# Prologue of the raw Bass adaLN + FFN kernel: conditioning load moved to another queue, warm-up matmuls added, first transpose hoisted, and the expert-mix aggregation and its evacuation reordered

A Trainium2 kernel in raw Bass, reviewed for correctness before it was run.

## The reference

~~~python
import numpy as np
import jax
import jax.numpy as jnp
def _softmax(x, axis=-1):
    return jax.nn.softmax(x, axis=axis)
def _gelu(x):
    return jax.nn.gelu(x, approximate=True)
def _silu(x):
    return jax.nn.silu(x)
def _sigmoid(x):
    return jax.nn.sigmoid(x)
def _layernorm(x, axis=-1, eps=1e-05):
    m = jnp.mean(x, axis=axis, keepdims=True)
    v = jnp.var(x, axis=axis, keepdims=True)
    return (x - m) / jnp.sqrt(v + eps)
def _scatter_add(tgt, idx, src, axis=0):
    return tgt.at[idx].add(src)
def _segment_sum(src, seg, n):
    return jax.ops.segment_sum(src, seg, n)
kernel_name = 'mk_adaln_ffn_d1_seqx_r4_d0a503'
def setup_inputs(seed: int=0):
    np.random.seed(seed)
    _w = jnp.asarray
    def _rec_inputs():
        import jax
        import jax.numpy as jnp
        _rk = jax.random.key(seed)
        x = -0.000125 + 0.9999 * jax.random.normal(jax.random.fold_in(_rk, 1), (32, 64, 1024), jnp.float32)
        _lenS = 64 - jax.random.randint(jax.random.fold_in(_rk, 7), (32,), 0, max(1, 64 // 4) + 1, jnp.int32)
        _lenS2 = 64 - jax.random.randint(jax.random.fold_in(_rk, 8), (32,), 0, max(1, 64 // 4) + 1, jnp.int32)
        cond_128 = 0.0061147 + 1.02565 * jax.random.normal(jax.random.fold_in(_rk, 11), (32, 128), jnp.float32)
        return (x, cond_128)
    x, cond_128 = _rec_inputs()
    def _L0_cond_setup():
        import jax, jax.numpy as jnp
        import numpy as np
        K = 8
        T = 1.0
        D_EMBD = 128
        IN_C = 64
        OUT_C = 64
        BS = 32
        H = 1024
        HID = 128
        key = jax.random.key(seed)
        ks = jax.random.split(key, 10)
        s = lambda fan_in: 1.0 / np.sqrt(fan_in)
        return {'x': jax.random.normal(ks[0], (BS, IN_C, H), dtype=jnp.float32), 'embedding': jax.random.normal(ks[1], (BS, D_EMBD), dtype=jnp.float32), 'W0': jax.random.normal(ks[2], (D_EMBD, HID), dtype=jnp.float32) * s(D_EMBD), 'b0': jnp.zeros((HID,), dtype=jnp.float32), 'W1': jax.random.normal(ks[3], (HID, HID), dtype=jnp.float32) * s(HID), 'b1': jnp.zeros((HID,), dtype=jnp.float32), 'W2': jax.random.normal(ks[4], (HID, K), dtype=jnp.float32) * s(HID), 'b2': jnp.zeros((K,), dtype=jnp.float32), 'weight': jax.random.normal(ks[5], (K, OUT_C, IN_C, 1), dtype=jnp.float32) * s(IN_C), 'bias_k': jax.random.normal(ks[6], (K, OUT_C), dtype=jnp.float32) * 0.1}
    _L0_cond_all = _L0_cond_setup()
    _L0_cond_in = {k: v for k, v in _L0_cond_all.items() if k in ('W0', 'b0', 'W1', 'b1', 'W2', 'b2', 'weight', 'bias_k')}
    del _L0_cond_all
    def _L0_ffn_setup():
        import jax, jax.numpy as jnp
        import numpy as np
        B, L, H, Dh, M = (4, 512, 16, 64, 256)
        D = H * Dh
        key = jax.random.key(seed)
        kx, ku, kd, kp = jax.random.split(key, 4)
        x = jax.random.normal(kx, (B, L, D), dtype=jnp.float32)
        up = jax.random.normal(ku, (H, Dh, M), dtype=jnp.float32)
        down = jax.random.normal(kd, (H, M, Dh), dtype=jnp.float32)
        perm = jax.random.permutation(kp, D)
        return {'x': x, 'up': up, 'down': down, 'perm': perm}
    _L0_ffn_all = _L0_ffn_setup()
    _L0_ffn_in = {k: v for k, v in _L0_ffn_all.items() if k in ('up', 'down', 'perm')}
    del _L0_ffn_all
    return {'x': x, 'cond_128': cond_128, 'L0_cond_W0': _L0_cond_in['W0'], 'L0_cond_b0': _L0_cond_in['b0'], 'L0_cond_W1': _L0_cond_in['W1'], 'L0_cond_b1': _L0_cond_in['b1'], 'L0_cond_W2': _L0_cond_in['W2'], 'L0_cond_b2': _L0_cond_in['b2'], 'L0_cond_weight': _L0_cond_in['weight'], 'L0_cond_bias_k': _L0_cond_in['bias_k'], 'L0_ffn_up': _L0_ffn_in['up'], 'L0_ffn_down': _L0_ffn_in['down'], 'L0_ffn_perm': _L0_ffn_in['perm']}
def reference(x, cond_128, L0_cond_W0, L0_cond_b0, L0_cond_W1, L0_cond_b1, L0_cond_W2, L0_cond_b2, L0_cond_weight, L0_cond_bias_k, L0_ffn_up, L0_ffn_down, L0_ffn_perm):
    import jax
    import jax.numpy as jnp
    def _L0_cond_ref(x, embedding, W0, b0, W1, b1, W2, b2, weight, bias_k):
        import jax, jax.numpy as jnp
        import numpy as np
        K = 8
        T = 1.0
        D_EMBD = 128
        IN_C = 64
        OUT_C = 64
        BS = 32
        H = 1024
        HID = 128
        h = jax.nn.gelu(embedding @ W0 + b0, approximate=False)
        h = jax.nn.gelu(h @ W1 + b1, approximate=False)
        att = jax.nn.softmax((h @ W2 + b2) / T, axis=-1)
        agg_w = jnp.einsum('bk,koi->boi', att, weight[..., 0])
        agg_b = att @ bias_k
        out = jnp.einsum('boi,bih->boh', agg_w, x) + agg_b[:, :, None]
        return out
    def _L0_ffn_ref(x, up, down, perm):
        import jax, jax.numpy as jnp
        import numpy as np
        B, L, H, Dh, M = (4, 512, 16, 64, 256)
        D = H * Dh
        b, l, Dm = x.shape
        h, d = (up.shape[0], up.shape[1])
        unperm = jnp.argsort(perm)
        t = x.reshape(b * l, Dm)
        t = t[:, perm]
        t = t.reshape(b * l, h, d)
        t = jnp.einsum('bhd,hdm->bhm', t, up)
        t = jax.nn.gelu(t, approximate=False)
        t = jnp.einsum('bhm,hmd->bhd', t, down)
        t = t.reshape(b * l, h * d)
        t = t[:, unperm]
        out = t.reshape(b, l, Dm)
        return out
    x = x + _L0_ffn_ref(_L0_cond_ref(x, cond_128, L0_cond_W0, L0_cond_b0, L0_cond_W1, L0_cond_b1, L0_cond_W2, L0_cond_b2, L0_cond_weight, L0_cond_bias_k), L0_ffn_up, L0_ffn_down, L0_ffn_perm)
    return x
_drawn_inputs = setup_inputs
def setup_inputs(seed=0):
    import zlib
    import numpy as np
    out = dict(_drawn_inputs(seed))
    spreads = {'L0_cond_b0': (0.0, 0.1), 'L0_cond_b1': (0.0, 0.1), 'L0_cond_b2': (0.0, 0.1)}
    factors = {}
    for name, (base, spread) in spreads.items():
        noise = np.random.default_rng([zlib.crc32(name.encode()), seed]).standard_normal(out[name].shape)
        drawn = base * np.exp(spread * noise) if base else spread * noise
        out[name] = jnp.asarray(drawn.astype(out[name].dtype))
    for name, factor in factors.items():
        out[name] = (out[name] * factor).astype(out[name].dtype)
    return out
~~~

## The kernel before

This version passed the check below.

~~~python
import concourse.bass as bass
from concourse import mybir
from contextlib import ExitStack
B, CH, D = 32, 64, 1024
H, DH, M = 16, 64, 256
E_IN, HID, K = 128, 128, 8
P = 128
TOK = B * CH
TW = 512
QT = TOK // TW
CHUNKS = D // P
TILES = CHUNKS * QT
BQ = B // QT
PAIRS = BQ // 2
HEADS = P // DH
MC = M // P
RING = 2 * QT
LAG = 2
OB = CH // 16
ROWS = D * QT
C_EMB = 0
C_W0 = C_EMB + B
C_B0 = C_W0 + HID
C_FIRST = C_B0 + 1
C_W1 = C_FIRST
C_B1 = C_W1 + HID
C_W2 = C_B1 + 1
C_B2 = C_W2 + K
C_ID = C_B2 + K
C_SEL = C_ID + P
C_BK = C_SEL + 16
C_COND = C_BK + CH
C_WK = C_COND
C_ALL = C_WK + OB * P
def adaln_ffn(nc, xt, perm, packed, up_l, down_l, out):
    f32, f32r, i32 = mybir.dt.float32, mybir.dt.float32r, mybir.dt.int32
    ALU, ACT, AX = mybir.AluOpType, mybir.ActivationFunctionType, mybir.AxisListType
    ctx = ExitStack()
    with ctx:
        def sb(name, shape, dt=f32):
            return ctx.enter_context(nc.sbuf_tensor(name, shape, dt))
        def sem(name):
            return ctx.enter_context(nc.semaphore(name))
        cond = sb("cond", [P, C_ALL])
        h1 = sb("h1", [P, B])
        h2 = sb("h2", [P, B])
        logits = sb("logits", [B, K])
        top = sb("top", [B, 1])
        neg_top = sb("neg_top", [B, 1])
        expd = sb("expd", [B, K])
        warm = sb("warm", [B, 1])
        total = sb("total", [B, 1])
        inv_total = sb("inv_total", [B, 1])
        att_rep = sb("att_rep", [B, K, 16])
        att_sel = sb("att_sel", [P, B, 16])
        att_t = sb("att_t", [P, B])
        mix_b_row = sb("mix_b_row", [B, CH])
        mix_w = sb("mix_w", [P, B // 2, 2, CH])
        mix_b = sb("mix_b", [P, TOK])
        bias_dram = nc.dram_tensor("bias_dram", (TOK,), f32, kind="Internal").ap()
        perm_sb = sb("perm_sb", [P, CHUNKS], i32)
        idx_all = sb("idx_all", [P, CHUNKS, QT], i32)
        idx = sb("idx", [P, RING], i32)
        g = sb("g", [P, RING, TW])
        xp = sb("xp", [P, 2, TW])
        t = sb("t", [P, 2, TW])
        ts = sb("ts", [P, 2, HEADS, TW], f32r)
        hid = sb("hid", [P, 2, MC, HEADS, TW])
        up_raw = sb("up_raw", [P, 2, HEADS, M])
        up_hi = sb("up_hi", [P, 2, HEADS, M], f32r)
        up_lo = sb("up_lo", [P, 2, HEADS, M], f32r)
        dn = sb("dn", [P, 2, HEADS, MC, DH])
        ps = ctx.enter_context(nc.psum_tensor("ps", [P, 8, TW], f32))
        HB, XB, TB, YB = 0, 4, 5, 6
        s_perm, s_first, s_cond, s_experts = sem("s_perm"), sem("s_first"), sem("s_cond"), sem("s_experts")
        s_idx_all, s_idx, s_passed = sem("s_idx_all"), sem("s_idx"), sem("s_passed")
        s_zero = sem("s_zero")
        s_cmm, s_cact, s_cdve = sem("s_cmm"), sem("s_cact"), sem("s_cdve")
        s_sel = sem("s_sel")
        s_att_t, s_aggb, s_bias_row, s_bias_out = sem("s_att_t"), sem("s_aggb"), sem("s_bias_row"), sem("s_bias_out")
        s_aggw, s_mixw = sem("s_aggw"), sem("s_mixw")
        s_mixb = [sem(f"s_mixb{q}") for q in range(QT)]
        s_gathered = [sem(f"s_gathered{r}") for r in range(RING)]
        s_scattered = [sem(f"s_scattered{r}") for r in range(RING)]
        s_up = [sem(f"s_up{r}") for r in range(2)]
        s_dn = [sem(f"s_dn{r}") for r in range(2)]
        s_up_hi, s_up_split = sem("s_up_hi"), sem("s_up_split")
        s_trans, s_xp = sem("s_trans"), sem("s_xp")
        s_mix, s_t = sem("s_mix"), sem("s_t")
        s_hi, s_lo = sem("s_hi"), sem("s_lo")
        s_upped, s_gelu = sem("s_upped"), sem("s_gelu")
        s_down, s_final = sem("s_down"), sem("s_final")
        def steps(eng, step):
            for r in range(-2, 3):
                step(0, r)
            with eng.Fori(0, TILES - 2 * RING + 1, RING) as base:
                for r in range(3, RING + 3):
                    step(base, r)
            for r in range(3, RING + 1):
                step(TILES - RING, r)
        def exists(base, r):
            return not isinstance(base, int) or 0 <= base + r < TILES
        def first(base, r):
            return r if isinstance(base, int) and base == 0 else None
        AB = [YB + 1, HB + 1, HB + 2, HB + 3]
        agg_w = [ps[:, bank, :].rearrange("p (n a h o) -> p n a h o", n=OB, h=2, o=16) for bank in AB]
        block = ctx.enter_context(nc.Block())
        @block.sync
        def _(sp):
            sp.dma_start(perm_sb[:, :], perm).then_inc(s_perm, 16)
            def load(up_row, down_row, r):
                for half in range(2):
                    sp.dma_start(up_raw[half * DH:(half + 1) * DH, r, :, :].rearrange("p e m -> p (e m)"),
                                 up_l[bass.ds(up_row, DH), :]).then_inc(s_up[r], 16)
                sp.dma_start(dn[:, r, :, :, :].rearrange("p e c d -> p (e c d)"),
                             down_l[bass.ds(down_row, P), :]).then_inc(s_dn[r], 16)
            sp.dma_start(cond[:, C_COND:C_ALL], packed[:, C_COND:C_ALL]).then_inc(s_experts, 16)
            load(0, 0, 0)
            sp.wait_ge(s_bias_row, 1)
            sp.dma_start(bias_dram.rearrange("(b o) -> b o", o=CH), mix_b_row[:, :]).then_inc(s_bias_out, 16)
            sp.wait_ge(s_bias_out, 16)
            for q in range(QT):
                sp.dma_start(mix_b[:, q * TW:(q + 1) * TW],
                             bias_dram[q * TW:(q + 1) * TW].rearrange("(a n) -> a n", a=1).broadcast_to((P, TW))
                             ).then_inc(s_mixb[q], 16)
            load(DH, P, 1)
            with sp.Fori(2, CHUNKS - 1, 2) as chunk:
                for r in range(2):
                    sp.wait_ge(s_down, (chunk + (r - 1)) * QT)
                    load((chunk + r) * DH, (chunk + r) * P, r)
        @block.gpsimd
        def _(pool):
            nc.gpsimd.memset(mix_w[:, :, :, :], 0.0).then_inc(s_zero, 1)
            pool.wait_ge(s_idx_all, QT)
            nc.gpsimd.tensor_copy(idx[:, :], idx_all[:, 0:2, :].rearrange("p c q -> p (c q)")).then_inc(s_idx, 1)
            pool.wait_ge(s_idx, 1)
            def gather(r):
                pool.indirect_dma_start(out=g[:, r, :], out_offset=None, in_=xt,
                                        in_offset=bass.IndirectOffsetOnAxis(ap=idx[:, r:r + 1], axis=0),
                                        ).then_inc(s_gathered[r], 16)
            def split(base, c):
                r = c % 2
                pool.wait_ge(s_up[r], (base + c - r) * 16 + 32)
                if not isinstance(base, int) or base + c >= 2:
                    pool.wait_ge(s_upped, (base + (c - 1)) * QT * MC)
                    pool.sem_inc(s_passed, 1)
                nc.gpsimd.tensor_copy(up_hi[:, r, :, :], up_raw[:, r, :, :]).then_inc(s_up_hi, 1)
                pool.wait_ge(s_up_hi, base + c + 1)
                nc.gpsimd.tensor_tensor(up_lo[:, r, :, :], up_raw[:, r, :, :], up_hi[:, r, :, :].bitcast(f32),
                                        ALU.subtract).then_inc(s_up_split, 1)
            for r in range(RING):
                gather(r)
                if r == 3:
                    split(0, 0)
            split(0, 1)
            def scatter(base, r):
                slot = r % RING
                pool.wait_ge(s_final, base + r + 1)
                pool.sem_inc(s_passed, 1)
                pool.indirect_dma_start(out=out,
                                        out_offset=bass.IndirectOffsetOnAxis(ap=idx[:, slot:slot + 1], axis=0),
                                        in_=g[:, slot, :], in_offset=None).then_inc(s_scattered[slot], 16)
            def refill(base, r):
                pool.wait_ge(s_scattered[r], base * (16 // RING) + 16)
                nc.gpsimd.tensor_copy(idx[:, r:r + 1], idx_flat[:, bass.ds(base + (RING + r), 1)]).then_inc(s_idx, 1)
                pool.wait_ge(s_idx, base + (r + 2))
                pool.sem_inc(s_passed, 1)
                gather(r)
            idx_flat = idx_all[:, :, :].rearrange("p c q -> p (c q)")
            for r in range(LAG):
                scatter(0, r)
            with pool.Fori(0, TILES - 2 * RING + 1, RING) as base:
                for r in range(RING):
                    scatter(base, r + LAG)
                    refill(base, r)
                    if r % QT == 2:
                        split(base // QT, 2 + r // QT)
            for r in range(LAG, RING):
                scatter(TILES - RING, r)
            for r in range(RING):
                pool.wait_ge(s_scattered[r], (TILES // RING) * 16)
        @block.scalar
        def _(act):
            b0, b1 = cond[:, C_B0:C_B0 + 1], cond[:, C_B1:C_B1 + 1]
            act.dma_start(cond[:, 0:C_FIRST], packed[:, 0:C_FIRST]).then_inc(s_first, 16)
            act.dma_start(cond[:, C_FIRST:C_COND], packed[:, C_FIRST:C_COND]).then_inc(s_cond, 16)
            act.wait_ge(s_cmm, 1)
            nc.scalar.activation(h1[:, :], ps[:, HB, 0:B], ACT.Gelu, bias=b0).then_inc(s_cact, 1)
            act.wait_ge(s_cmm, 2)
            nc.scalar.activation(h2[:, :], ps[:, HB, 64:64 + B], ACT.Gelu, bias=b1).then_inc(s_cact, 1)
            act.wait_ge(s_cdve, 2)
            nc.scalar.activation(expd[:, :], logits[:, :], ACT.Exp, bias=neg_top[:, :],
                                 accum_out=total[:, :]).then_inc(s_cact, 1)
            nc.scalar.activation(warm[:, :], neg_top[:, :], ACT.Gelu)
            act.wait_ge(s_aggb, 1)
            nc.scalar.activation(mix_b_row[:, :], ps[0:B, YB, 0:CH], ACT.Copy).then_inc(s_bias_row, 1)
            def take_mix(q):
                if q == 0:
                    act.wait_ge(s_zero, 1)
                act.wait_ge(s_aggw, q + 1)
                nc.scalar.activation(mix_w[DH:P, q * PAIRS:(q + 1) * PAIRS, 1, :].rearrange("p a (n o) -> p n a o", n=OB),
                                     agg_w[q][DH:P, :, :, 1, :], ACT.Copy).then_inc(s_mixw, 1)
            def hi(base, r, e):
                if not exists(base, r):
                    return
                act.wait_ge(s_t, base + r + 1)
                if not isinstance(base, int) or base + r >= 2:
                    act.wait_ge(s_upped, (base + (r - 1)) * MC)
                rows = slice(e * DH, (e + 1) * DH)
                nc.scalar.activation(ts[rows, r % 2, e, :], t[rows, r % 2, :], ACT.Copy).then_inc(s_hi, 1)
            def gelu(base, r, c):
                if not exists(base, r):
                    return
                act.wait_ge(s_upped, (base + r) * MC + c + 1)
                if not isinstance(base, int) or base + r >= 2:
                    act.wait_ge(s_down, (base + (r - 1)))
                nc.scalar.activation(hid[:, r % 2, c, :, :], ps[:, HB + 2 * c:HB + 2 * c + 2, :],
                                     ACT.Gelu).then_inc(s_gelu, 1)
            def step(base, r):
                if first(base, r) == -1:
                    take_mix(0)
                    take_mix(1)
                hi(base, r + 1, 0)
                hi(base, r + 1, 1)
                if first(base, r) == -1:
                    take_mix(2)
                    take_mix(3)
                gelu(base, r, 0)
                gelu(base, r, 1)
            steps(act, step)
        @block.vector
        def _(dve):
            dve.wait_ge(s_perm, 16)
            for q in range(QT):
                nc.vector.tensor_scalar(idx_all[:, :, q], perm_sb[:, :], QT, q, ALU.mult, ALU.add).then_inc(s_idx_all, 1)
            dve.wait_ge(s_cmm, 3)
            nc.vector.tensor_tensor(logits[:, :], ps[0:B, HB, 128:128 + K], cond[0:B, C_B2:C_B2 + K],
                                    ALU.add).then_inc(s_cdve, 1)
            dve.wait_ge(s_cdve, 1)
            nc.vector.tensor_reduce(neg_top[:, :], logits[:, :], AX.X, ALU.max, negate=True).then_inc(s_cdve, 1)
            dve.wait_ge(s_cact, 3)
            nc.vector.reciprocal(inv_total[:, :], total[:, :]).then_inc(s_cdve, 1)
            dve.wait_ge(s_cdve, 3)
            nc.vector.tensor_scalar(att_rep[:, :, :], expd[:, :].rearrange("p (k a) -> p k a", a=1).broadcast_to((B, K, 16)),
                                    inv_total[:, :], None, ALU.mult).then_inc(s_cdve, 1)
            dve.wait_ge(s_cmm, 4)
            def select(q):
                nc.vector.tensor_tensor(att_sel[:, q * BQ:(q + 1) * BQ, :],
                                        ps[:, HB, 192 + q * BQ:192 + (q + 1) * BQ].rearrange("p (b a) -> p b a", a=1).broadcast_to((P, BQ, 16)),
                                        cond[:, C_SEL:C_SEL + 16].rearrange("p (a o) -> p a o", a=1).broadcast_to((P, BQ, 16)),
                                        ALU.mult).then_inc(s_sel, 1)
            def take_mix(q):
                if q == 0:
                    dve.wait_ge(s_zero, 1)
                dve.wait_ge(s_aggw, q + 1)
                nc.vector.tensor_copy(mix_w[0:DH, q * PAIRS:(q + 1) * PAIRS, 0, :].rearrange("p a (n o) -> p n a o", n=OB),
                                      agg_w[q][0:DH, :, :, 0, :]).then_inc(s_mixw, 1)
            def take_xp(base, r):
                if not exists(base, r):
                    return
                dve.wait_ge(s_trans, base + r + 1)
                if not isinstance(base, int) or base + r >= 2:
                    dve.wait_ge(s_mix, base + (r - 1))
                nc.vector.tensor_copy(xp[:, r % 2, :], ps[:, XB, :]).then_inc(s_xp, 1)
            def take_t(base, r):
                if not exists(base, r):
                    return
                q = r % QT
                if isinstance(base, int) and base + r < QT:
                    dve.wait_ge(s_mixb[r], 16)
                dve.wait_ge(s_mix, base + r + 1)
                if not isinstance(base, int) or base + r >= 2:
                    dve.wait_ge(s_hi, (base + (r - 1)) * HEADS)
                nc.vector.tensor_tensor(t[:, r % 2, :], ps[:, TB, :],
                                        mix_b[:, q * TW:(q + 1) * TW],
                                        ALU.add).then_inc(s_t, 1)
            def lo(base, r, e):
                if not exists(base, r):
                    return
                dve.wait_ge(s_hi, (base + r) * HEADS + e + 1)
                rows = slice(e * DH, (e + 1) * DH)
                other = slice((1 - e) * DH, (2 - e) * DH)
                nc.vector.tensor_tensor(ts[other, r % 2, e, :], t[rows, r % 2, :], ts[rows, r % 2, e, :].bitcast(f32),
                                        ALU.subtract).then_inc(s_lo, 1)
            def final(base, r):
                if not exists(base, r):
                    return
                dve.wait_ge(s_down, base + r + 1)
                nc.vector.tensor_tensor(g[:, r % RING, :], ps[:, YB + r % 2, :], g[:, r % RING, :],
                                        ALU.add).then_inc(s_final, 1)
            nc.vector.tensor_copy(att_t[:, :], ps[:, HB, 192:192 + B]).then_inc(s_att_t, 1)
            select(0)
            def step(base, r):
                if first(base, r) == -1:
                    take_mix(0)
                    take_mix(1)
                    take_xp(base, r + 2)
                take_t(base, r + 1)
                lo(base, r + 1, 0)
                lo(base, r + 1, 1)
                if first(base, r) == -1:
                    take_mix(2)
                    take_mix(3)
                else:
                    take_xp(base, r + 2)
                if first(base, r) == -2:
                    for q in range(1, QT):
                        select(q)
                final(base, r - 1)
            steps(dve, step)
        @block.tensor
        def _(pe):
            ident = cond[:, C_ID:C_ID + P]
            pe.wait_ge(s_first, 16)
            nc.tensor.matmul(ps[:, HB, 0:B], cond[:, C_W0:C_W0 + HID], cond[:, C_EMB:C_EMB + B],
                             start=True, stop=True).then_inc(s_cmm, 1)
            pe.wait_ge(s_cond, 16)
            pe.wait_ge(s_cact, 1)
            nc.tensor.matmul(ps[:, HB, 64:64 + B], cond[:, C_W1:C_W1 + HID], h1[:, :],
                             start=True, stop=True).then_inc(s_cmm, 1)
            pe.wait_ge(s_cact, 2)
            nc.tensor.matmul(ps[0:B, HB, 128:128 + K], h2[:, :], cond[:, C_W2:C_W2 + K],
                             start=True, stop=True).then_inc(s_cmm, 1)
            pe.wait_ge(s_cdve, 4)
            nc.tensor.matmul(ps[:, HB, 192:192 + B], att_rep[:, :, :].rearrange("p k a -> p (k a)"),
                             cond[0:B, C_ID:C_ID + B], start=True, stop=True).then_inc(s_cmm, 1)
            pe.wait_ge(s_att_t, 1)
            nc.tensor.matmul(ps[0:B, YB, 0:CH], att_t[:, :], cond[:, C_BK:C_BK + CH],
                             start=True, stop=True).then_inc(s_aggb, 1)
            def aggregate(q):
                if q == 0:
                    pe.wait_ge(s_experts, 16)
                pe.wait_ge(s_sel, q + 1)
                rhs = att_sel[:, q * BQ:(q + 1) * BQ, :].rearrange("p b o -> p (b o)")
                for n in range(OB):
                    last = nc.tensor.matmul(ps[:, AB[q], n * P:(n + 1) * P], cond[:, C_WK + n * P:C_WK + (n + 1) * P],
                                            rhs, start=True, stop=True)
                last.then_inc(s_aggw, 1)
            def trans(base, r):
                if not exists(base, r):
                    return
                slot = r % RING
                pe.wait_ge(s_gathered[slot], (base + (r - slot)) * (16 // RING) + 16)
                if not isinstance(base, int) or base + r >= 1:
                    pe.wait_ge(s_xp, base + r)
                for a in range(PAIRS):
                    last = nc.tensor.transpose(ps[:, XB, a * P:(a + 1) * P], g[:, slot, a * P:(a + 1) * P], ident)
                last.then_inc(s_trans, 1)
            def mix(base, r):
                if not exists(base, r):
                    return
                pe.wait_ge(s_xp, base + r + 1)
                if isinstance(base, int) and base + r < QT:
                    pe.wait_ge(s_mixw, 2 * (r + 1))
                if not isinstance(base, int) or base + r >= 1:
                    pe.wait_ge(s_t, base + r)
                for a in range(PAIRS):
                    pair = (r % QT) * PAIRS + a
                    last = nc.tensor.matmul(ps[:, TB, a * P:(a + 1) * P], xp[:, r % 2, a * P:(a + 1) * P],
                                            mix_w[:, pair, :, :].rearrange("p h o -> p (h o)"),
                                            start=True, stop=True)
                last.then_inc(s_mix, 1)
            def up(base, r, c):
                if not exists(base, r):
                    return
                w = (r % RING) // QT
                if c == 0:
                    pe.wait_ge(s_lo, (base + r + 1) * HEADS)
                    if r % QT == 0:
                        pe.wait_ge(s_up_split, (base // QT) + (r // QT + 1))
                if not isinstance(base, int) or base + r >= 1:
                    pe.wait_ge(s_gelu, (base + (r - 1)) * MC + c + 1)
                else:
                    pe.wait_ge(s_mixw, 2 * QT)
                for e in range(HEADS):
                    for n, wt in enumerate((up_hi, up_lo)):
                        last = nc.tensor.matmul(ps[:, HB + 2 * c + e, :], wt[:, w, e, c * P:(c + 1) * P],
                                                ts[:, r % 2, e, :], start=(n == 0), stop=(n == 1))
                last.then_inc(s_upped, 1)
            def down(base, r, c):
                if not exists(base, r):
                    return
                slot = r % RING
                w = slot // QT
                if c == 0:
                    if r % QT == 0:
                        pe.wait_ge(s_dn[w], (base + (r - slot)) * (16 // RING) + 16)
                    if not isinstance(base, int) or base + r >= 2:
                        pe.wait_ge(s_final, base + (r - 1))
                    elif base + r == 0:
                        pe.wait_ge(s_bias_row, 1)
                pe.wait_ge(s_gelu, (base + r) * MC + c + 1)
                for e in range(HEADS):
                    last = nc.tensor.matmul(ps[e * DH:(e + 1) * DH, YB + r % 2, :], dn[:, w, e, c, :],
                                            hid[:, r % 2, c, e, :], start=(c == 0), stop=(c == MC - 1))
                if c == MC - 1:
                    last.then_inc(s_down, 1)
            def step(base, r):
                if first(base, r) == -1:
                    aggregate(0)
                mix(base, r + 1)
                if first(base, r) == -1:
                    aggregate(1)
                up(base, r, 0)
                up(base, r, 1)
                trans(base, r + 2)
                if first(base, r) == -1:
                    aggregate(2)
                    aggregate(3)
                down(base, r - 1, 0)
                down(base, r - 1, 1)
            steps(pe, step)
def kernel(**inputs):
    import numpy as np
    import concourse.bacc as bacc
    from concourse import mybir as mb
    from concourse.bass_utils import run_bass_kernel_spmd
    a = {name: np.asarray(v) for name, v in inputs.items()}
    xt = np.ascontiguousarray(a["x"].reshape(TOK, D).T).reshape(ROWS, TW)
    perm = np.ascontiguousarray(a["L0_ffn_perm"].reshape(CHUNKS, P).T)
    bcast = lambda v: np.broadcast_to(v, (P,) + v.shape)
    experts = a["L0_cond_weight"].reshape(K, OB, 16, CH).transpose(0, 2, 1, 3).reshape(P, OB, 1, CH)
    bias_k = np.zeros((K, 16, CH), np.float32)
    bias_k[:, 0] = a["L0_cond_bias_k"]
    packed = np.concatenate([
        a["cond_128"].T, a["L0_cond_W0"], a["L0_cond_b0"].reshape(P, 1),
        a["L0_cond_W1"], a["L0_cond_b1"].reshape(P, 1), a["L0_cond_W2"], bcast(a["L0_cond_b2"]),
        np.eye(P, dtype=np.float32), np.tile(np.eye(16, dtype=np.float32), (K, 1)),
        bias_k.reshape(P, CH), np.broadcast_to(experts, (P, OB, 2, CH)).reshape(P, OB * P),
    ], axis=1)
    up_l = np.ascontiguousarray(a["L0_ffn_up"].reshape(CHUNKS, HEADS, DH, M).transpose(0, 2, 1, 3)).reshape(CHUNKS * DH, HEADS * M)
    down_l = np.ascontiguousarray(a["L0_ffn_down"].reshape(CHUNKS, HEADS, MC, P, DH).transpose(0, 3, 1, 2, 4)).reshape(CHUNKS * P, HEADS * MC * DH)
    nc = bacc.Bacc("TRN2", target_bir_lowering=False, num_devices=1)
    arrays, args = {}, []
    for name, v in (("xt", xt), ("perm", perm), ("packed", packed), ("up_l", up_l), ("down_l", down_l)):
        arrays[name] = v
        args.append(nc.dram_tensor(name, v.shape, mb.dt.from_np(v.dtype), kind="ExternalInput").ap())
    out = nc.dram_tensor("out", (ROWS, TW), mb.dt.float32, kind="ExternalOutput").ap()
    adaln_ffn(nc, *args, out)
    r = run_bass_kernel_spmd(nc, [arrays], core_ids=[0])
    got = r.results[0]["out"]
    return np.ascontiguousarray(got.reshape(D, TOK).T).reshape(B, CH, D)
~~~

## The change

The change shortens the start of the kernel, before the 32-tile pipeline is full. The second conditioning load moves to the sync queue, and spare matmuls into an idle PSUM bank keep TensorE's clock up while it waits for the small MLP. The first tile's transpose moves ahead of the attention matmuls, and two mix aggregations are issued back to back so that ScalarE and VectorE can evacuate them sooner, with less interleaving among the first tile's steps.

~~~diff
--- before.py
+++ after.py
@@ -107,8 +107,9 @@
         block = ctx.enter_context(nc.Block())
         @block.sync
         def _(sp):
             sp.dma_start(perm_sb[:, :], perm).then_inc(s_perm, 16)
+            sp.dma_start(cond[:, C_FIRST:C_COND], packed[:, C_FIRST:C_COND]).then_inc(s_cond, 16)
             def load(up_row, down_row, r):
                 for half in range(2):
                     sp.dma_start(up_raw[half * DH:(half + 1) * DH, r, :, :].rearrange("p e m -> p (e m)"),
                                  up_l[bass.ds(up_row, DH), :]).then_inc(s_up[r], 16)
@@ -182,9 +183,8 @@
         @block.scalar
         def _(act):
             b0, b1 = cond[:, C_B0:C_B0 + 1], cond[:, C_B1:C_B1 + 1]
             act.dma_start(cond[:, 0:C_FIRST], packed[:, 0:C_FIRST]).then_inc(s_first, 16)
-            act.dma_start(cond[:, C_FIRST:C_COND], packed[:, C_FIRST:C_COND]).then_inc(s_cond, 16)
             act.wait_ge(s_cmm, 1)
             nc.scalar.activation(h1[:, :], ps[:, HB, 0:B], ACT.Gelu, bias=b0).then_inc(s_cact, 1)
             act.wait_ge(s_cmm, 2)
             nc.scalar.activation(h2[:, :], ps[:, HB, 64:64 + B], ACT.Gelu, bias=b1).then_inc(s_cact, 1)
@@ -217,15 +217,12 @@
                 nc.scalar.activation(hid[:, r % 2, c, :, :], ps[:, HB + 2 * c:HB + 2 * c + 2, :],
                                      ACT.Gelu).then_inc(s_gelu, 1)
             def step(base, r):
                 if first(base, r) == -1:
-                    take_mix(0)
-                    take_mix(1)
+                    for q in range(QT):
+                        take_mix(q)
                 hi(base, r + 1, 0)
                 hi(base, r + 1, 1)
-                if first(base, r) == -1:
-                    take_mix(2)
-                    take_mix(3)
                 gelu(base, r, 0)
                 gelu(base, r, 1)
             steps(act, step)
         @block.vector
@@ -292,17 +289,17 @@
             select(0)
             def step(base, r):
                 if first(base, r) == -1:
                     take_mix(0)
+                    take_xp(base, r + 2)
                     take_mix(1)
-                    take_xp(base, r + 2)
+                    take_mix(2)
                 take_t(base, r + 1)
+                if first(base, r) == -1:
+                    take_mix(3)
                 lo(base, r + 1, 0)
                 lo(base, r + 1, 1)
-                if first(base, r) == -1:
-                    take_mix(2)
-                    take_mix(3)
-                else:
+                if first(base, r) != -1:
                     take_xp(base, r + 2)
                 if first(base, r) == -2:
                     for q in range(1, QT):
                         select(q)
@@ -311,23 +308,23 @@
         @block.tensor
         def _(pe):
             ident = cond[:, C_ID:C_ID + P]
             pe.wait_ge(s_first, 16)
+            def warm_up(n):
+                for _ in range(n):
+                    nc.tensor.matmul(ps[:, YB + 1, 0:HID], cond[:, C_W0:C_W0 + HID], cond[:, C_W0:C_W0 + HID],
+                                     start=True, stop=True)
             nc.tensor.matmul(ps[:, HB, 0:B], cond[:, C_W0:C_W0 + HID], cond[:, C_EMB:C_EMB + B],
                              start=True, stop=True).then_inc(s_cmm, 1)
+            warm_up(2)
             pe.wait_ge(s_cond, 16)
             pe.wait_ge(s_cact, 1)
             nc.tensor.matmul(ps[:, HB, 64:64 + B], cond[:, C_W1:C_W1 + HID], h1[:, :],
                              start=True, stop=True).then_inc(s_cmm, 1)
+            warm_up(1)
             pe.wait_ge(s_cact, 2)
             nc.tensor.matmul(ps[0:B, HB, 128:128 + K], h2[:, :], cond[:, C_W2:C_W2 + K],
                              start=True, stop=True).then_inc(s_cmm, 1)
-            pe.wait_ge(s_cdve, 4)
-            nc.tensor.matmul(ps[:, HB, 192:192 + B], att_rep[:, :, :].rearrange("p k a -> p (k a)"),
-                             cond[0:B, C_ID:C_ID + B], start=True, stop=True).then_inc(s_cmm, 1)
-            pe.wait_ge(s_att_t, 1)
-            nc.tensor.matmul(ps[0:B, YB, 0:CH], att_t[:, :], cond[:, C_BK:C_BK + CH],
-                             start=True, stop=True).then_inc(s_aggb, 1)
             def aggregate(q):
                 if q == 0:
                     pe.wait_ge(s_experts, 16)
                 pe.wait_ge(s_sel, q + 1)
@@ -345,8 +342,17 @@
                     pe.wait_ge(s_xp, base + r)
                 for a in range(PAIRS):
                     last = nc.tensor.transpose(ps[:, XB, a * P:(a + 1) * P], g[:, slot, a * P:(a + 1) * P], ident)
                 last.then_inc(s_trans, 1)
+            warm_up(4)
+            trans(0, 0)
+            pe.wait_ge(s_cdve, 4)
+            nc.tensor.matmul(ps[:, HB, 192:192 + B], att_rep[:, :, :].rearrange("p k a -> p (k a)"),
+                             cond[0:B, C_ID:C_ID + B], start=True, stop=True).then_inc(s_cmm, 1)
+            pe.wait_ge(s_att_t, 1)
+            nc.tensor.matmul(ps[0:B, YB, 0:CH], att_t[:, :], cond[:, C_BK:C_BK + CH],
+                             start=True, stop=True).then_inc(s_aggb, 1)
+            warm_up(1)
             def mix(base, r):
                 if not exists(base, r):
                     return
                 pe.wait_ge(s_xp, base + r + 1)
@@ -397,14 +403,14 @@
                     last.then_inc(s_down, 1)
             def step(base, r):
                 if first(base, r) == -1:
                     aggregate(0)
+                    aggregate(1)
                 mix(base, r + 1)
-                if first(base, r) == -1:
-                    aggregate(1)
                 up(base, r, 0)
                 up(base, r, 1)
-                trans(base, r + 2)
+                if first(base, r) != -2:
+                    trans(base, r + 2)
                 if first(base, r) == -1:
                     aggregate(2)
                     aggregate(3)
                 down(base, r - 1, 0)
~~~

## The check

The check is the build for the chip, then a run in the instruction-level simulator with its race detector on. The run must end, and the outputs must be finite and agree with the reference within bounds. The ways it can end:

A. it passes
B. a data race: two accesses to the same memory (SBUF, PSUM or DRAM) that nothing orders, a PSUM bank conflict among them
C. a semaphore race: a wait that different increments can meet, or an increment or clear that is not ordered with a wait and can change what the wait sees
D. deadlock or hang: instructions wait on each other for ever, whether the build finds the cycle, the simulator stops, or the run times out
E. NaN or inf turns up in an output or on the way
F. wrong values: finite, but they differ from the reference by more than the check allows
G. a read of memory that was never written or still holds another tile's data, or an access out of bounds
H. the build refuses the kernel: no space, an operand or instruction that the hardware rules do not allow, or a check of the builder such as low-precision accumulation
I. the chip stops the program with an error

## The review, before the run

**Moved load.** `cond[:, C_FIRST:C_COND]` is now loaded by sync, still with +16 on `s_cond`. PE still waits `s_cond` 16 before W1, W2, `ident` and `C_BK`. ACT reads `b1` after `s_cmm` 2, and DVE reads `C_B2` and `C_SEL` after `s_cmm` 3. All are ordered through PE. Safe.

**Warm-up matmuls.** They read W0, which `s_first` covers, and write bank 7 (`YB + 1`), columns 0:128. Nobody reads that result. The next user of bank 7 is `aggregate(0)`, on the same in-order engine and with `start=True`. No warm-up follows `aggregate(0)`. ACT and DVE are reading bank 0 at that time, so there is no bank conflict. Safe.

**Hoisted `trans(0, 0)`.** It needs `s_gathered[0]` >= 16 and `ident`. The gather depends only on perm, DVE's index work and Pool, none of which waits for PE. It writes bank 4, which is untouched before. `step(0, -2)` skips its copy, so `s_trans` still counts one per tile. Safe.

**Deadlock.** DVE runs `take_mix(0)`, `take_xp(0,1)`, `take_mix(1)`, `take_mix(2)`, `take_t(0,0)`, `take_mix(3)`. PE runs aggregates 0 and 1, `mix(0,0)`, `trans(0,1)`, then aggregates 2 and 3. Every wait has a producer that can reach it. ACT's `hi` now follows all four of its copies, and these need only `s_zero` 1 and `s_aggw` 4. No cycle.

**Bank reuse.** `up(0,0,c)` overwrites banks 0 to 3 after `s_mixw` >= 8, the full total, so every evacuation is complete. `down(1, ...)` reuses bank 7 later still. Safe.

**`s_mixw`, the place that deserves the least trust.** Two engines increment this semaphore. ACT adds one per quarter for partitions 64:128 (A0 to A3), and DVE adds one per quarter for partitions 0:64 (D0 to D3). PE waits `pe.wait_ge(s_mixw, 2 * (r + 1))`. A count of 2 means "A0 and D0" only if neither engine can run a quarter ahead.

Before the change that held:
- `aggregate(1)` came after `mix(0,0)`, so A1 and D1, which need `s_aggw` 2, could not precede the wait for 2.
- A2 sat behind `hi(0,0)`, hence behind `s_t` 1 and D1. D2 sat behind `lo`, hence behind ACT's `hi` and A1. A count of 4 was exactly A0, A1, D0, D1.

After the change both guards are gone:
- `mix(0,0)`, wait for 2: both aggregates precede it. ACT can run A0 then A1 and reach 2 with D0 outstanding. The other wait, `s_xp` >= 1, is met by `take_xp(0,0)` in step -2, before D0, so it does not help. `mix(0,0)` then reads `mix_w[:, 0..3]` while DVE may still be writing its lower half. D1 cannot run ahead, because `take_xp(0,1)` needs `trans(0,1)`, but A1 can.
- `mix(0,1)`, wait for 4: D0, D1, D2 plus A0 also make 4. `s_xp` >= 2 and `s_t` >= 1 prove DVE progress only, and nothing proves A1.

In likely timing D0 lands before A1. Both engines begin quarter 0 on `s_aggw` 1, each copy is 256 elements, and A1 must wait for four more fp32 matmuls. DVE has `take_xp` and three selects ahead of D0, which narrows the gap. The values are therefore probably right in one simulated run, but different increments can meet the wait and A1 is unordered with it. The detector should object to that at the semaphore, before or instead of objecting to the `mix_w` bytes.

**Other counts.** `mix(0,2)` and `mix(0,3)` come after `up(0,0)`'s wait for 8, so they are safe. `s_aggw`, `s_sel`, `s_trans`, `s_xp`, `s_t` and `s_hi` each have one incrementing engine. Shapes, dtypes and numerics are unchanged. `mix_w` is zeroed before either engine's first copy, through `s_zero`.

Chances: A 0.17, B 0.14, C 0.63, D 0.02, E 0.005, F 0.01, G 0.01, H 0.01, I 0.005.

Forecast: C

## The result

The version failed with a semaphore race.

~~~text
SemaphoreRace: Activation (I-418) increments semaphore 117:s_mixw from 2 to 3 and is not ordered after PE (I-1024)'s wait for it >= 2, which can be met by DVE (I-709) (incremented it to 1) and also by this update: on hardware the wait may pass after either.
~~~

## The repair

A later version passed the same check. Against the failing version:

~~~diff
--- before.py
+++ after.py
@@ -78,7 +78,7 @@
         s_cmm, s_cact, s_cdve = sem("s_cmm"), sem("s_cact"), sem("s_cdve")
         s_sel = sem("s_sel")
         s_att_t, s_aggb, s_bias_row, s_bias_out = sem("s_att_t"), sem("s_aggb"), sem("s_bias_row"), sem("s_bias_out")
-        s_aggw, s_mixw = sem("s_aggw"), sem("s_mixw")
+        s_aggw, s_mixw_odd, s_mixw_even = sem("s_aggw"), sem("s_mixw_odd"), sem("s_mixw_even")
         s_mixb = [sem(f"s_mixb{q}") for q in range(QT)]
         s_gathered = [sem(f"s_gathered{r}") for r in range(RING)]
         s_scattered = [sem(f"s_scattered{r}") for r in range(RING)]
@@ -199,7 +199,7 @@
                     act.wait_ge(s_zero, 1)
                 act.wait_ge(s_aggw, q + 1)
                 nc.scalar.activation(mix_w[DH:P, q * PAIRS:(q + 1) * PAIRS, 1, :].rearrange("p a (n o) -> p n a o", n=OB),
-                                     agg_w[q][DH:P, :, :, 1, :], ACT.Copy).then_inc(s_mixw, 1)
+                                     agg_w[q][DH:P, :, :, 1, :], ACT.Copy).then_inc(s_mixw_odd, 1)
             def hi(base, r, e):
                 if not exists(base, r):
                     return
@@ -251,7 +251,7 @@
                     dve.wait_ge(s_zero, 1)
                 dve.wait_ge(s_aggw, q + 1)
                 nc.vector.tensor_copy(mix_w[0:DH, q * PAIRS:(q + 1) * PAIRS, 0, :].rearrange("p a (n o) -> p n a o", n=OB),
-                                      agg_w[q][0:DH, :, :, 0, :]).then_inc(s_mixw, 1)
+                                      agg_w[q][0:DH, :, :, 0, :]).then_inc(s_mixw_even, 1)
             def take_xp(base, r):
                 if not exists(base, r):
                     return
@@ -357,7 +357,8 @@
                     return
                 pe.wait_ge(s_xp, base + r + 1)
                 if isinstance(base, int) and base + r < QT:
-                    pe.wait_ge(s_mixw, 2 * (r + 1))
+                    pe.wait_ge(s_mixw_even, r + 1)
+                    pe.wait_ge(s_mixw_odd, r + 1)
                 if not isinstance(base, int) or base + r >= 1:
                     pe.wait_ge(s_t, base + r)
                 for a in range(PAIRS):
@@ -377,7 +378,8 @@
                 if not isinstance(base, int) or base + r >= 1:
                     pe.wait_ge(s_gelu, (base + (r - 1)) * MC + c + 1)
                 else:
-                    pe.wait_ge(s_mixw, 2 * QT)
+                    pe.wait_ge(s_mixw_even, QT)
+                    pe.wait_ge(s_mixw_odd, QT)
                 for e in range(HEADS):
                     for n, wt in enumerate((up_hi, up_lo)):
                         last = nc.tensor.matmul(ps[:, HB + 2 * c + e, :], wt[:, w, e, c * P:(c + 1) * P],
~~~

## Why

**The lines.** `s_mixw` was raised by two engines. ACT's `take_mix(q)` adds one after copying partitions 64:128 of a quarter (call these A0 to A3), and DVE's adds one after copying partitions 0:64 (D0 to D3). PE waits for a sum: `pe.wait_ge(s_mixw, 2 * (r + 1))`. That sum means "both halves of quarters 0 to r" only while neither engine can count a later quarter early.

**What the change removed.** Previously PE ran `aggregate(0)`, `mix(base, r + 1)`, `aggregate(1)`. A1 and D1 wait for `s_aggw` 2, so neither could come before the wait for 2 had passed. The changed `step` calls `aggregate(0)` and `aggregate(1)` ahead of `mix(base, r + 1)`. That move alone opens the wait for 2, since ACT already ran quarters 0 and 1 back to back.

**How the message arises.**
- The only wait on `s_mixw` for 2 is in `mix(0, 0)`. The others ask for 4, 6 or 8. So I-1024 is that wait.
- DVE's first increment took the count to 1, so I-709 is D0.
- The second increment cannot be D1. D1 follows `take_xp(base, r + 2)`, which needs `s_trans` 2, and PE issues that transpose after `mix(0, 0)`. It is therefore A0.
- ACT's increment from 2 to 3 is then A1, which is I-418.

The simulated order D0, A0, A1 was a good one. Nothing orders A1 after the wait, though, and A0 with A1 reaches 2 without D0. `mix(0, 0)` could then read `mix_w` partitions 0:64 before DVE has written them. Its other wait, `s_xp` 1, is met by a copy that DVE makes before D0.

**A second opening.** `mix(0, 1)` waits for 4, and D0, D1, D2 with A0 make 4. Its waits on `s_xp` and `s_t` prove DVE's progress, but nothing proves A1. DVE's reordered copies opened this one: D2 no longer follows `lo`, whose wait on `s_hi` used to put it after A1. The message reports the wait for 2 alone, so this case is not shown by a run.

**The repair.** ACT now increments `s_mixw_odd` and DVE `s_mixw_even`. `mix` waits `r + 1` on each. Each semaphore has one in-order engine raising it, so `r + 1` on both means quarters 0 to r are copied in both halves. A1 can no longer stand in for D0, nor D2 for A1. This cures the fault, because the missing order now exists, and it leaves the new schedule as it was.

The two waits in `up` had to follow the split, but they fixed nothing. The old wait for `2 * QT` asked for all eight increments and was already sound.

The moved load, the warm-up matmuls and the hoisted transpose had no part in the fault. The repair diff leaves them unchanged, and the repaired version passed.

**Not settled.** The message does not show whether the failing version's output would have been right. Putting `aggregate(1)` back after `mix(base, r + 1)` should close the wait for 2, but not the wait for 4 (not run).

## On a chip

It could do harm: if ScalarE finishes two quarters before VectorE finishes one, the first mix can read the lower half of `mix_w` as the memset's zeros or half-copied, which would give finite wrong values that nothing in the kernel reports. This rests on the code and on the tool's words "on hardware the wait may pass after either"; the Trainium skill's "Trainium Architecture — The Big Picture" says engines run in parallel and are ordered only by semaphores. How often that order would occur on a chip is not shown.

## The review in hindsight

The review named the semaphore, the wait and the fault class. The deciding step was asking what a count of 2 can consist of: "ACT can run A0 then A1 and reach 2 with D0 outstanding". It then looked for another wait that would prove D0 and rejected `s_xp`, because `take_xp(0,0)` comes before D0 on DVE.

Comparing with the earlier order showed why the same wait used to be sound. The guess "In likely timing D0 lands before A1" agrees with the message, where DVE made the first increment. Rightly, it did not take that timing as an ordering.

One supporting line is loose. For the warm-ups it says "ACT and DVE are reading bank 0 at that time". The last `warm_up(1)` follows the matmul that raises `s_aggb`, when ACT may be reading `ps[0:B, YB, 0:CH]` in bank 6 and DVE `XB` in bank 4. Neither is bank 7, so the conclusion holds.

## What to carry to other kernels

When two engines raise one semaphore and a third waits for a sum below the full total, list every set of increments that can make up that sum. Check that only one set can, and that it contains the producers the reader needs. A reordering that lets one producer run an item ahead can break such a wait without touching its line, so recheck these waits whenever instructions move between engines' steps. Here one semaphore per producing compute engine, each raised in order and waited on separately, removed the question. The Trainium skill's "DMA: Bandwidth & Descriptors" warns of the same arithmetic for two DMAs in flight that share one semaphore, and there asks for one semaphore per in-flight slot, not one per stream.
